# In-degree count: one wide matmul per group of four items, with the bucket one-hots built directly in the reversed group order

A Trainium2 kernel in raw Bass, reviewed for correctness before it was run.

## The reference

~~~python
import numpy as np
import jax
import jax.numpy as jnp
def _softmax(x, axis=-1):
    return jax.nn.softmax(x, axis=axis)
def _gelu(x):
    return jax.nn.gelu(x, approximate=True)
def _silu(x):
    return jax.nn.silu(x)
def _sigmoid(x):
    return jax.nn.sigmoid(x)
def _layernorm(x, axis=-1, eps=1e-05):
    m = jnp.mean(x, axis=axis, keepdims=True)
    v = jnp.var(x, axis=axis, keepdims=True)
    return (x - m) / jnp.sqrt(v + eps)
def _scatter_add(tgt, idx, src, axis=0):
    return tgt.at[idx].add(src)
def _segment_sum(src, seg, n):
    return jax.ops.segment_sum(src, seg, n)
kernel_name = 'mk_gnn_preln_d2_gnn_r32_a3cde5'
def setup_inputs(seed: int=0):
    np.random.seed(seed)
    _w = jnp.asarray
    def _rec_inputs():
        import jax
        import jax.numpy as jnp
        _gk = jax.random.key(seed)
        x = 0.0003989 + 1 * jax.random.normal(jax.random.fold_in(_gk, 1), (3125, 128), jnp.float32)
        src = jax.random.randint(jax.random.fold_in(_gk, 2), (100000,), 0, 3125, jnp.int32)
        dst = jax.random.randint(jax.random.fold_in(_gk, 3), (100000,), 0, 3125, jnp.int32)
        _o = jnp.argsort(dst, stable=True)
        src = src[_o]
        dst = dst[_o]
        edge_weight = jax.random.uniform(jax.random.fold_in(_gk, 13), (100000,), jnp.float32, 0.0, 0.999999)
        return (x, src, dst, edge_weight)
    x, src, dst, edge_weight = _rec_inputs()
    def _L0_gnn_setup():
        import jax, jax.numpy as jnp
        import numpy as np
        N = 50000
        E_RAND = 25000
        D_IN = 128
        H = 8
        HD = 16
        D_OUT = H * HD
        D_FF = 4 * D_OUT
        HOP = 5
        ALPHA = 0.15
        SLOPE = 0.2
        EPS = 1e-05
        def _layer_norm(x, g, b):
            mu = jnp.mean(x, axis=-1, keepdims=True)
            var = jnp.var(x, axis=-1, keepdims=True)
            return (x - mu) * jax.lax.rsqrt(var + EPS) * g + b
        key = jax.random.key(seed)
        ks = jax.random.split(key, 10)
        src_r = jax.random.randint(ks[0], (E_RAND,), 0, N)
        dst_r = jax.random.randint(ks[1], (E_RAND,), 0, N)
        loop = jnp.arange(N)
        src = jnp.concatenate([src_r, loop])
        dst = jnp.concatenate([dst_r, loop])
        feat = jax.random.normal(ks[2], (N, D_IN), dtype=jnp.float32)
        s = 0.05
        return {'feat': feat, 'src': src, 'dst': dst, 'ln1_g': jnp.ones((D_IN,), jnp.float32), 'ln1_b': jnp.zeros((D_IN,), jnp.float32), 'W_head': jax.random.normal(ks[3], (D_OUT, D_IN), jnp.float32) * s, 'W_tail': jax.random.normal(ks[4], (D_OUT, D_IN), jnp.float32) * s, 'W_ent': jax.random.normal(ks[5], (D_OUT, D_IN), jnp.float32) * s, 'attn': jax.random.normal(ks[6], (1, H, HD), jnp.float32) * s, 'ln2_g': jnp.ones((D_OUT,), jnp.float32), 'ln2_b': jnp.zeros((D_OUT,), jnp.float32), 'W_ff1': jax.random.normal(ks[7], (D_FF, D_OUT), jnp.float32) * s, 'b_ff1': jnp.zeros((D_FF,), jnp.float32), 'W_ff2': jax.random.normal(ks[8], (D_OUT, D_FF), jnp.float32) * s, 'b_ff2': jnp.zeros((D_OUT,), jnp.float32)}
    _L0_gnn_all = _L0_gnn_setup()
    _L0_gnn_in = {k: v for k, v in _L0_gnn_all.items() if k in ('ln1_g', 'ln1_b', 'W_head', 'W_tail', 'W_ent', 'attn', 'ln2_g', 'ln2_b', 'W_ff1', 'b_ff1', 'W_ff2', 'b_ff2')}
    del _L0_gnn_all
    def _L1_gnn_setup():
        import jax, jax.numpy as jnp
        import numpy as np
        N = 50000
        E = 50000
        F = 128
        def _gcn_norm(src, dst, w, n):
            loops = jnp.arange(n, dtype=src.dtype)
            src_a = jnp.concatenate([src, loops])
            dst_a = jnp.concatenate([dst, loops])
            w_a = jnp.concatenate([w, jnp.ones((n,), w.dtype)])
            deg = jax.ops.segment_sum(w_a, dst_a, num_segments=n)
            dinv = jnp.where(deg > 0, jax.lax.rsqrt(deg), 0.0)
            norm = dinv[src_a] * w_a * dinv[dst_a]
            return (src_a, dst_a, norm)
        def _gcn_conv(x, src_a, dst_a, norm, W, b, n):
            h = x @ W
            msg = h[src_a] * norm[:, None]
            out = jax.ops.segment_sum(msg, dst_a, num_segments=n)
            return out + b
        key = jax.random.key(seed)
        ks = jax.random.split(key, 10)
        s = 1.0 / np.sqrt(F)
        return {'x': jax.random.normal(ks[0], (N, F), jnp.float32), 'edge_index': jax.random.randint(ks[1], (2, E), 0, N, dtype=jnp.int64), 'edge_attr': jax.random.uniform(ks[2], (E,), jnp.float32), 'W0': jax.random.normal(ks[3], (F, F), jnp.float32) * s, 'b0': jnp.zeros((F,), jnp.float32), 'W1': jax.random.normal(ks[4], (F, F), jnp.float32) * s, 'b1': jnp.zeros((F,), jnp.float32), 'W2': jax.random.normal(ks[5], (F, F), jnp.float32) * s, 'b2': jnp.zeros((F,), jnp.float32)}
    _L1_gnn_all = _L1_gnn_setup()
    _L1_gnn_in = {k: v for k, v in _L1_gnn_all.items() if k in ('W0', 'b0', 'W1', 'b1', 'W2', 'b2')}
    del _L1_gnn_all
    return {'x': x, 'src': src, 'dst': dst, 'edge_weight': edge_weight, 'L0_gnn_ln1_g': _L0_gnn_in['ln1_g'], 'L0_gnn_ln1_b': _L0_gnn_in['ln1_b'], 'L0_gnn_W_head': _L0_gnn_in['W_head'], 'L0_gnn_W_tail': _L0_gnn_in['W_tail'], 'L0_gnn_W_ent': _L0_gnn_in['W_ent'], 'L0_gnn_attn': _L0_gnn_in['attn'], 'L0_gnn_ln2_g': _L0_gnn_in['ln2_g'], 'L0_gnn_ln2_b': _L0_gnn_in['ln2_b'], 'L0_gnn_W_ff1': _L0_gnn_in['W_ff1'], 'L0_gnn_b_ff1': _L0_gnn_in['b_ff1'], 'L0_gnn_W_ff2': _L0_gnn_in['W_ff2'], 'L0_gnn_b_ff2': _L0_gnn_in['b_ff2'], 'L1_gnn_W0': _L1_gnn_in['W0'], 'L1_gnn_b0': _L1_gnn_in['b0'], 'L1_gnn_W1': _L1_gnn_in['W1'], 'L1_gnn_b1': _L1_gnn_in['b1'], 'L1_gnn_W2': _L1_gnn_in['W2'], 'L1_gnn_b2': _L1_gnn_in['b2']}
def reference(x, src, dst, edge_weight, L0_gnn_ln1_g, L0_gnn_ln1_b, L0_gnn_W_head, L0_gnn_W_tail, L0_gnn_W_ent, L0_gnn_attn, L0_gnn_ln2_g, L0_gnn_ln2_b, L0_gnn_W_ff1, L0_gnn_b_ff1, L0_gnn_W_ff2, L0_gnn_b_ff2, L1_gnn_W0, L1_gnn_b0, L1_gnn_W1, L1_gnn_b1, L1_gnn_W2, L1_gnn_b2):
    import jax
    import jax.numpy as jnp
    def _L0_gnn_ref(feat, src, dst, ln1_g, ln1_b, W_head, W_tail, W_ent, attn, ln2_g, ln2_b, W_ff1, b_ff1, W_ff2, b_ff2):
        import jax, jax.numpy as jnp
        import numpy as np
        N = 50000
        E_RAND = 25000
        D_IN = 128
        H = 8
        HD = 16
        D_OUT = H * HD
        D_FF = 4 * D_OUT
        HOP = 5
        ALPHA = 0.15
        SLOPE = 0.2
        EPS = 1e-05
        def _layer_norm(x, g, b):
            mu = jnp.mean(x, axis=-1, keepdims=True)
            var = jnp.var(x, axis=-1, keepdims=True)
            return (x - mu) * jax.lax.rsqrt(var + EPS) * g + b
        n = feat.shape[0]
        h = _layer_norm(feat, ln1_g, ln1_b)
        fh = (h @ W_head.T).reshape(n, H, HD)
        ft = (h @ W_tail.T).reshape(n, H, HD)
        fe = (h @ W_ent.T).reshape(n, H, HD)
        e = jax.nn.leaky_relu(fh[src] * ft[dst], SLOPE)
        e = jnp.einsum('ehd,xhd->eh', e, attn)
        deg = jax.ops.segment_sum(jnp.ones_like(dst, dtype=feat.dtype), dst, num_segments=n)
        log_in = jnp.log(deg)
        e = e * log_in[dst][:, None] / HD
        emax = jax.ops.segment_max(e, dst, num_segments=n)
        ex = jnp.exp(e - emax[dst])
        esum = jax.ops.segment_sum(ex, dst, num_segments=n)
        a = ex / esum[dst]
        feat0 = fe
        f = feat0
        for _ in range(HOP):
            msg = f[src] * a[:, :, None]
            agg = jax.ops.segment_sum(msg, dst, num_segments=n)
            f = (1.0 - ALPHA) * agg + ALPHA * feat0
        rst = f + feat.reshape(n, H, HD)
        rst = rst.reshape(n, D_OUT)
        x = _layer_norm(rst, ln2_g, ln2_b)
        ff = jax.nn.relu(x @ W_ff1.T + b_ff1) @ W_ff2.T + b_ff2
        return ff + rst
    def _L1_gnn_ref(x, edge_index, edge_attr, W0, b0, W1, b1, W2, b2):
        import jax, jax.numpy as jnp
        import numpy as np
        N = 50000
        E = 50000
        F = 128
        def _gcn_norm(src, dst, w, n):
            loops = jnp.arange(n, dtype=src.dtype)
            src_a = jnp.concatenate([src, loops])
            dst_a = jnp.concatenate([dst, loops])
            w_a = jnp.concatenate([w, jnp.ones((n,), w.dtype)])
            deg = jax.ops.segment_sum(w_a, dst_a, num_segments=n)
            dinv = jnp.where(deg > 0, jax.lax.rsqrt(deg), 0.0)
            norm = dinv[src_a] * w_a * dinv[dst_a]
            return (src_a, dst_a, norm)
        def _gcn_conv(x, src_a, dst_a, norm, W, b, n):
            h = x @ W
            msg = h[src_a] * norm[:, None]
            out = jax.ops.segment_sum(msg, dst_a, num_segments=n)
            return out + b
        n = x.shape[0]
        src, dst = (edge_index[0], edge_index[1])
        src_a, dst_a, norm = _gcn_norm(src, dst, edge_attr, n)
        h = jax.nn.relu(_gcn_conv(x, src_a, dst_a, norm, W0, b0, n))
        h = jax.nn.relu(_gcn_conv(h, src_a, dst_a, norm, W1, b1, n))
        return _gcn_conv(h, src_a, dst_a, norm, W2, b2, n)
    edge_index = jnp.stack([src, dst])
    h = jnp.maximum(_layernorm(x, axis=-1), 0.0)
    x = x + _L0_gnn_ref(h, src, dst, L0_gnn_ln1_g, L0_gnn_ln1_b, L0_gnn_W_head, L0_gnn_W_tail, L0_gnn_W_ent, L0_gnn_attn, L0_gnn_ln2_g, L0_gnn_ln2_b, L0_gnn_W_ff1, L0_gnn_b_ff1, L0_gnn_W_ff2, L0_gnn_b_ff2)
    h = jnp.maximum(_layernorm(x, axis=-1), 0.0)
    x = x + _L1_gnn_ref(h, edge_index, edge_weight, L1_gnn_W0, L1_gnn_b0, L1_gnn_W1, L1_gnn_b1, L1_gnn_W2, L1_gnn_b2)
    return x
_drawn_inputs = setup_inputs
def setup_inputs(seed=0):
    import zlib
    import numpy as np
    out = dict(_drawn_inputs(seed))
    spreads = {'L0_gnn_ln1_g': (1.0, 0.6),
     'L0_gnn_ln1_b': (0.0, 0.1),
     'L0_gnn_ln2_g': (1.0, 0.2),
     'L0_gnn_ln2_b': (0.0, 0.282),
     'L0_gnn_b_ff1': (0.0, 0.1),
     'L0_gnn_b_ff2': (0.0, 0.1),
     'L1_gnn_b0': (0.0, 0.269),
     'L1_gnn_b1': (0.0, 0.1),
     'L1_gnn_b2': (0.0, 0.1)}
    factors = {'edge_weight': 48.759, 'L0_gnn_W_head': 8.0, 'L0_gnn_W_tail': 8.0, 'L0_gnn_attn': 8.0}
    for name, (base, spread) in spreads.items():
        noise = np.random.default_rng([zlib.crc32(name.encode()), seed]).standard_normal(out[name].shape)
        drawn = base * np.exp(spread * noise) if base else spread * noise
        out[name] = jnp.asarray(drawn.astype(out[name].dtype))
    for name, factor in factors.items():
        out[name] = (out[name] * factor).astype(out[name].dtype)
    return out
~~~

## The kernel before

This version passed the check below.

Parts that the change does not touch are left out, as marked.

~~~python
from contextlib import ExitStack
import concourse.bass as bass
from concourse import mybir
F32 = mybir.dt.float32
BF16 = mybir.dt.bfloat16
I32 = mybir.dt.int32
ALU = mybir.AluOpType
ACT = mybir.ActivationFunctionType
AX = mybir.AxisListType
P = 128
N_NODES = 3125
N_EDGES = 100000
F = 128
BN = 125
NB = N_NODES // BN
HEADS, HD = 8, 16
D_FF = 4 * F
FFC = D_FF // P
HOPS, ALPHA, SLOPE, EPS = 5, 0.15, 0.2, 1e-5
LAYERS = 3
TILES = -(-N_EDGES // P)
CHUNKS = 16
ITEM_COUNT = N_EDGES // P + NB
G = 4
SLOTS = 4
PER_ITER = G * SLOTS
ITEMS = -(-ITEM_COUNT // PER_ITER) * PER_ITER
ITERS = ITEMS // PER_ITER
GROUPS = ITERS * SLOTS
CI = ITEMS // CHUNKS
L = CI * P
KB = -(-ITEMS // P)
BANK = 512
BPB = BANK // F
BANKS = -(-NB // BPB)
BIG = 1e30
PAD_ITEMS = ITEMS - ITEM_COUNT
FULL_ITERS = ITERS - PAD_ITEMS
assert PAD_ITEMS < CI and CI == ITERS
AHEAD = SLOTS - 1
TABLES = HOPS - 1
WN = 5
WINDOWS = N_NODES // WN
WPB = BN // WN
WIN_ITEM_COUNT = N_EDGES // P + WINDOWS
BG = 2
BUILD_HOPS = HOPS - 1
KW = -(-WIN_ITEM_COUNT // P)
WIN_ITEMS = KW * P
BUILD_ITERS = WIN_ITEMS // (BUILD_HOPS * SLOTS * BG)
CELL = NB * WN
ROW = P
WIN_SPARE = SLOTS * BG
RING = 5
assert FULL_ITERS < BUILD_ITERS < ITERS
assert WINDOWS * WN == N_NODES and WPB * WN == BN and BUILD_ITERS * BUILD_HOPS * SLOTS * BG == WIN_ITEMS
NEXT_BANK = (5, 6, 5, 6, 7)
assert NB % RING == 0 and len(NEXT_BANK) == RING
KEY = 32
assert KEY > NB
ROUND = 1.5 * 2.0 ** 23
PROJ_BATCHES = -(-NB // BANKS)
SCANS = 4
EXP_PARTS = 3
RADIX_BITS = 6
RADIX = 1 << RADIX_BITS
SORT_PASSES = 2
assert N_NODES + BN < RADIX ** SORT_PASSES
W_SUMS = (NB + 1) * F
MASKS = 8
assert PER_ITER == CHUNKS and ITEMS % CHUNKS == 0 and CHUNKS * HEADS == P and NB * BN == N_NODES
assert W_SUMS + NB + 1 <= BANKS * BANK and BANKS < 8
def bank_buckets(k):
    return k * BPB, min(NB, (k + 1) * BPB)
def gnn_stack(nc, a, out):
    ctx = ExitStack()
    with ctx:
        def sb(name, shape, dt=F32):
            return ctx.enter_context(nc.sbuf_tensor(name, shape, dt))
        def sem(name):
            return ctx.enter_context(nc.semaphore(name))
        def dram(name, shape, dt=F32):
            return nc.dram_tensor(name, shape, dt, kind="Internal").ap()
# ... lines 84 to 95 left out
        ps = ctx.enter_context(nc.psum_tensor("ps", [P, 8 * BANK], F32))
        def bank(k, n=BANK):
            return ps[:, k * BANK:k * BANK + n]
        small = bank(7)
        h0 = sb("h0", [P, NB, F])
        fe_a = sb("fe_a", [P, NB, F])
# ... lines 102 to 111 left out
        ones = sb("ones", [P, P])
        zeros = sb("zeros", [1, BANK])
        raw = sb("raw", [P, WIN_ITEMS])
        w_raw = raw[:, 0:3 * F].rearrange("p (k f) -> p k f", f=F)
# ... lines 116 to 130 left out
        target = sb("target", [1, WIN_ITEMS], I32)
        w_deg = sb("w_deg", [P, NB])
        log_deg = sb("log_deg", [P, NB])
        dinv = sb("dinv", [P, NB])
        stat = sb("stat", [P, 4, NB])
        thr = sb("thr", [P, 3, NB + 1])
        disorder = sb("disorder", [P, 1], I32)
        thr_i = sb("thr_i", [P, NB + 1], I32)
        item_f = sb("item_f", [P, 4, KB])
        item_t = sb("item_t", [P, KB], I32)
        item_b = sb("item_b", [P, KB], I32)
        ge = sb("ge", [P, KB, NB])
        ge_rev = sb("ge_rev", [P, KB, NB])
        anti = sb("anti", [P, P])
        ends = sb("ends", [P, 4])
        rows = sb("rows", [1, 4, HEADS, CHUNKS])
        carry = sb("carry", [1, 5, HEADS * CHUNKS])
        carry_col = sb("carry_col", [P, 4])
        U = sb("U", [P, 3 * L])
        gap = sb("gap", [P, L + 2], BF16)
        e_sc, fw, bw = (U[:, k * L:(k + 1) * L] for k in range(3))
        key = bw
        at = [0]
        def part(n):
            at[0] += n
            assert at[0] <= 3 * L
# ... lines 157 to 160 left out
        turned_flat = part(NB * BN)
        hT = turned_flat
        hot_t = turned_flat[0:BN, 0:2 * G * P].rearrange("p (s g e) -> p s g e", s=2, g=G)
        ga_flat = part(SLOTS * G * 2 * F)
        ga_wide = ga_flat.rearrange("p (s g f) -> p s g f", s=SLOTS, g=G)
        ga = ga_flat.rearrange("p (s n) -> p s n", s=SLOTS)[:, :, 0:G * F].rearrange("p s (g f) -> p s g f", g=G)
        ffa = ga_flat[:, 0:FFC * BPB * BN].rearrange("p (c n) -> p c n", c=FFC)
        hot_flat = part(SLOTS * G * BN)
        hot = hot_flat.rearrange("p (s g f) -> p s g f", s=SLOTS, g=G)
        hot_b = hot_flat[:, 0:SLOTS * G * BN // 2].bitcast(BF16).rearrange("p (s f g) -> p s f g", s=SLOTS, g=G)
        iota_g = hT[:, 0:BN * G // 2].bitcast(BF16).rearrange("p (f g) -> p f g", g=G)
        dloc_b = hT[:, BN * G // 2:BN * G // 2 + KB * P // 2].bitcast(BF16)
        item_deg = ex_it[:].rearrange("p i h -> p (i h)")[:, 0:KB * BN].rearrange("p (k n) -> p k n", k=KB)
        dst_all = ga_flat[:, 0:TILES].bitcast(I32)
        dst_next = hT[:, TILES:2 * TILES].bitcast(I32)
        dst_allf = hT[:, 0:TILES]
        dst_allw = hT[:, 2 * TILES:3 * TILES]
        row_raw = [node[k].rearrange("p b f -> p (b f)")[:, 0:KB * P].rearrange("p (k e) -> p k e", e=P)
                   for k in range(3)]
        row_i = [row_raw[0].bitcast(I32), row_raw[1].bitcast(I32), row_raw[2]]
        row_f = [node[k].rearrange("p b f -> p (b f)")[:, KB * P:2 * KB * P].rearrange("p (k e) -> p k e", e=P)
                 for k in range(3)]
        sort_at = [0]
        def sort_part(*shape):
            n = shape[0] if len(shape) == 1 else shape[0] * shape[1]
# ... lines 186 to 278 left out
        hots_ready = sem("hots_ready")
        hots_used = sem("hots_used")
        item_degs = sem("item_degs")
        item_degs_out = sem("item_degs_out")
        degs_ready = sem("degs_ready")
        hot_turned = sem("hot_turned")
# ... lines 285 to 295 left out
        sort_summed = sem("sort_summed")
        sort_hot = sem("sort_hot")
        sort_prefix = sem("sort_prefix")
        sort_link = sem("sort_link")
        sort_ranked = sem("sort_ranked")
        sort_begun = sem("sort_begun")
        sort_moved = sem("sort_moved")
        sort_split = sem("sort_split")
        begun = sem("begun")
        got = [sem(f"got{k}") for k in range(SLOTS)]
        zeros_set = sem("zeros_set")
        slide_set = sem("slide_set")
        reversed_ = sem("reversed_")
        scores_done = sem("scores_done")
        tails_out = sem("tails_out")
        sums_out = sem("sums_out")
        gcn_done = sem("gcn_done")
        msgs_ready = sem("msgs_ready")
        groups_done = sem("groups_done")
        step_link = sem("step_link")
        var_ready = sem("var_ready")
        std_ready = sem("std_ready")
        logs_ready = sem("logs_ready")
        h_ready = sem("h_ready")
        turned = sem("turned")
# ... lines 321 to 362 left out
        WIN_COUNT_AT, WIN_GATHER_AT, WIN_ROWS_AT, WIN_TURN_AT = 8, 14, 22, 26
        WHY_BOUNDED = "a count of the NB bounds at or below the item"
# ... lines 365 to 373 left out
        LOADS = 3 + 3 + LAYERS + 6 + LAYERS
        block = ctx.enter_context(nc.Block())
        @block.sync
        def _(sp):
# ... lines 378 to 436 left out
            for c in range(CHUNKS):
                sp.dma_start(key[c * HEADS:(c + 1) * HEADS, :].rearrange("p (r e) -> p r e", e=P),
                             chunks[c].partition_broadcast(HEADS)).then_inc(key_in, 16)
            sp.wait_ge(exp_out, -(-CI // BPB))
            sp.dma_start(x_sb[0:BN], nodes_of(a["x"])).then_inc(x_again, 16)
            sp.wait_ge(win_out, 32)
# ... lines 443 to 446 left out
            with sp.Fori(0, ITERS) as r:
                for k in range(SLOTS):
                    sp.wait_ge(groups_done, r * SLOTS + (k + 1))
                    sp.dma_start(ga[:, k], edge_fe[:, bass.ds(item_of(r, k), G), :]).then_inc(loaded[k], 16)
            for k in range(SLOTS):
                sp.sem_inc(acc_out[k], 16 * BG)
# ... lines 453 to 504 left out
        def _(pool):
            pool.memset(ident[:], 0.0).then_inc(masks_set, 1)
            pool.wait_ge(masks_set, 1)
            pool.affine_select(out=ident[:], in_=ident[:], compare_op=ALU.not_equal, fill=1.0, base=0,
                               pattern=[[-1, P]], channel_multiplier=1).then_inc(masks_set, 1)
            pool.iota(iota_p[:], pattern=[[1, P]], base=0, channel_multiplier=0,
                      allow_small_or_imprecise_dtypes=True).then_inc(masks_set, 1)
            pool.iota(item_t[:], pattern=[[P, KB]], base=0, channel_multiplier=1).then_inc(masks_set, 1)
            pool.iota(thr[:, 0, :], pattern=[[1, NB + 1]], base=1, channel_multiplier=0,
                      allow_small_or_imprecise_dtypes=True).then_inc(masks_set, 1)
            pool.iota(step5[:], pattern=[[WN, WPB]], base=WN - 1, channel_multiplier=-1,
                      allow_small_or_imprecise_dtypes=True).then_inc(masks_set, 1)
            pool.iota(win_it[:], pattern=[[P, KW]], base=0, channel_multiplier=1,
                      allow_small_or_imprecise_dtypes=True).then_inc(masks_set, 1)
            pool.memset(slide[:], 0.0).then_inc(masks_set, 1)
            pool.wait_ge(masks_set, MASKS)
            pool.memset(slide[:, P - 1:P], 1.0).then_inc(slide_set, 1)
            pool.wait_ge(order_known, 1)
            with pool.If(pool.value_load(disorder[0:1, 0:1], min_val=0, max_val=TILES * P) != 0):
                pool.iota(s_iota, pattern=[[1, RADIX]], base=0, channel_multiplier=0,
                          allow_small_or_imprecise_dtypes=True).then_inc(sort_masks, 1)
                pool.memset(s_lower, 1.0).then_inc(sort_masks, 1)
                pool.wait_ge(sort_masks, 2)
                pool.affine_select(out=s_lower, in_=s_lower, compare_op=ALU.is_gt, fill=0.0, base=0,
                                   pattern=[[1, P]], channel_multiplier=-1).then_inc(sort_masks, 1)
                for n in range(SORT_PASSES):
                    with pool.Fori(0, TILES) as r:
# ... lines 532 to 568 left out
            pool.wait_ge(wrow_in, 16)
            pool.wait_ge(exp_out, -(-CI // BPB))
            chain(g.memset(win_acc, 0.0))
            chain(g.memset(win_same[:, 0:1], 0.0))
# ... lines 573 to 590 left out
        def _(act):
# ... lines 592 to 594 left out
            def turn_out(n):
                for k in range(BANKS):
                    b0, b1 = bank_buckets(k)
                    act.wait_ge(turned, n * BANKS + k + 1)
                    nc.scalar.copy(hT[:, b0 * BN:b1 * BN], bank(k, (b1 - b0) * BN)).then_inc(turned_out, 1)
            def stage_group(r, k, ahead=0):
                to = (k + ahead) % SLOTS
                nc.scalar.copy(stage[:, to, :], src_it[:, bass.ds(item_of(r, k, ahead), G)]).then_inc(staged, 1)
            def stage_pass(s):
                with act.Fori(0, ITERS) as r:
                    for k in range(SLOTS):
                        act.wait_ge(groups_done, r * SLOTS + (s * GROUPS + k + 1))
                        stage_group(r, k)
            std(1)
            std(2)
            turn_out(0)
            for q in range(PROJ_BATCHES):
                b0, b1 = q * BANKS, min(NB, (q + 1) * BANKS)
                act.wait_ge(proj_done, q + 1)
                for col, to in ((0, na), (2, x_sb)):
                    nc.scalar.copy(to[0:BN, b0:b1, :], proj_view(b1 - b0, col)).then_inc(proj_out, 1)
            act.wait_ge(items_ready, 1)
            for k in range(AHEAD):
                stage_group(0, k)
            act.wait_ge(item_degs, 1)
            nc.scalar.copy(item_deg, ps[:, 0:KB * BANK].rearrange("p (k n) -> p k n", n=BANK)[:, :, 0:BN]
                           ).then_inc(item_degs_out, 1)
            act.wait_ge(logs_ready, 1)
            nc.scalar.activation(log_deg[0:BN], log_deg[0:BN], ACT.Ln).then_inc(logs_ready, 1)
            def score_groups(r0, r1):
                with act.Fori(r0, r1) as r:
                    for k in range(SLOTS):
                        act.wait_ge(hot_turned, r * SLOTS + (k + 1))
                        nc.scalar.copy(hot_t[:, k % 2], bank(k % 2)[0:BN].rearrange("p (g e) -> p g e", g=G)
                                       ).then_inc(hot_t_out, 1)
                        act.wait_ge(scores_done, r * SLOTS + (SLOTS + k))
                        act.wait_ge(stored[(k + AHEAD) % SLOTS], r * 16 + 16)
                        stage_group(r, k, AHEAD)
            score_groups(0, WIN_TURN_AT)
            for n in range(4):
                act.wait_ge(win_turned, n + 1)
                nc.scalar.copy(win_rows[n], ps[:, 4 * BANK:4 * BANK + WIN_ITEMS]).then_inc(win_cols, 1)
            score_groups(WIN_TURN_AT, ITERS)
            act.wait_ge(key_free, 1)
            act.wait_ge(win_out, 32)
            for n in range(-(-CI // BPB)):
                j0, j1 = n * BPB, min(CI, (n + 1) * BPB)
                act.wait_ge(score_turned, n + 1)
                nc.scalar.copy(e_sc[:, j0 * P:j1 * P], bank(n % BANKS, (j1 - j0) * P)).then_inc(score_out, 1)
            for n in range(EXP_PARTS):
                act.wait_ge(shifted, n + 1)
                w = L // EXP_PARTS
                nc.scalar.activation(e_sc[:, n * w:(n + 1) * w], e_sc[:, n * w:(n + 1) * w],
                                     ACT.Exp).then_inc(exps_ready, 1)
            act.wait_ge(exp_out, -(-CI // BPB))
            for s in range(1, HOPS):
                stage_pass(s)
# ... lines 652 to 675 left out
        def _(pe):
            def clear(banks):
                for k in banks:
                    nc.tensor.matmul(bank(k), zeros[:, 0:P], zeros[:], start=True, stop=False, skip_group_check=True)
# ... lines 680 to 682 left out
            def sum_groups(s, r0, r1, building):
                with pe.Fori(r0, r1) as r:
                    for k in range(SLOTS):
                        if building:
                            pe.wait_ge(prod_ready, r * SLOTS + (steps_before(s) + k + 1))
                            pe.wait_ge(acc_ready, r * SLOTS + (steps_before(s) + k + 1))
                            for j in range(BG):
                                mm = nc.tensor.matmul(ps[:, 7 * BANK + j * CELL:7 * BANK + (j + 1) * CELL],
                                                      hot_p[:, k % 2, j, :], prod[:, k % 2, j, :],
                                                      start=True, stop=True)
                            mm.then_inc(cell_sums, 1)
                        pe.wait_ge(msgs_ready, r * (2 * SLOTS) + (msgs_before(s) + 2 * (k + 1)))
                        for j, b in enumerate(buckets_of(pe, item_of(r, k))):
# ... lines 696 to 699 left out
                            mm = nc.tensor.matmul(ps[0:BN, bass.ds(b * F, F)], hot[:, k, j, :], ga[:, k, j, :],
                                                  start=False, stop=False, skip_group_check=True)
                        mm.then_inc(groups_done, 1)
            def turn(n, rows_):
                pe.wait_ge(h_ready, n + 1)
# ... lines 705 to 711 left out
            pe.sem_inc(hots_used, SLOTS)
            pe.wait_ge(masks_set, MASKS)
            pe.wait_ge(zeros_set, 3)
            pe.wait_ge(counted, 1)
            nc.tensor.matmul(small[:, 0:NB + 1], ones[:], thr[:, 1, :], start=True, stop=True).then_inc(summed, 1)
            pe.wait_ge(order_known, 1)
            with pe.If(pe.value_load(disorder[0:1, 0:1], min_val=0, max_val=TILES * P) != 0):
# ... lines 719 to 728 left out
            for k in range(3):
                nc.tensor.transpose(bank(0)[:, k * F:(k + 1) * F], w_raw[:, k, :], ident[:])
            for c in range(FFC):
                nc.tensor.transpose(bank(1)[:, c * P:(c + 1) * P], ff1_raw[:, c, :], ident[:])
            for c in range(FFC):
                t = nc.tensor.transpose(bank(2)[:, c * F:(c + 1) * F], ff2_raw[:, c * P:(c + 1) * P], ident[:])
            t.then_inc(weights_turned, 1)
            pe.wait_ge(weights_ready, 3)
            pe.wait_ge(rows_ready, 2)
            for v in range(3):
# ... lines 739 to 741 left out
                for k in range(KB):
                    t = nc.tensor.transpose(bank(k, P), rows_[:, k, :], ident[:])
                t.then_inc(rows_turned, 1)
            turn(0, na)
            pe.wait_ge(turned_out, BANKS)
            for q in range(PROJ_BATCHES):
                b0, b1 = q * BANKS, min(NB, (q + 1) * BANKS)
                if q:
                    pe.wait_ge(proj_out, 2 * q)
                    pe.wait_ge(tails_out, 2 * q)
                for b in range(b0, b1):
                    mm = nc.tensor.matmul(bank(b - b0, 3 * F)[0:BN], hT[:, b * BN:(b + 1) * BN], w_qkv[:],
                                          start=True, stop=True)
                mm.then_inc(proj_done, 1)
            pe.wait_ge(proj_out, 2 * PROJ_BATCHES)
            pe.wait_ge(tails_out, 2 * PROJ_BATCHES)
            pe.wait_ge(slide_set, 1)
            nc.tensor.matmul(small[:, 0:KB * NB], anti[:], ge[:].rearrange("p k b -> p (k b)"), start=True,
                             stop=True).then_inc(reversed_, 1)
            clear(range(KB))
            per_block = P // PER_ITER
            for kb in range(KB):
                with pe.Fori(0, min(per_block, ITERS - kb * per_block)) as r:
                    for k in range(SLOTS):
                        pe.wait_ge(hots_ready, r * SLOTS + (kb * per_block * SLOTS + k + 1))
                        for j in range(G):
                            mm = nc.tensor.matmul(bank(kb, BN), slide[:, bass.ds(r * PER_ITER + (k * G + j), P)],
                                                  hot_b[:, k, :, j],
                                                  start=False, stop=False, skip_group_check=True)
                        mm.then_inc(hots_used, 1)
            pe.drain().then_inc(item_degs, 1)
            pe.wait_ge(item_degs_out, 1)
            for k in range(KB):
                mm = nc.tensor.matmul(small[0:BN, 0:NB], item_deg[:, k, :], ge_rev[:, k, :], start=(k == 0),
                                      stop=(k == KB - 1))
            mm.then_inc(degs_ready, 1)
            pe.wait_ge(scaled, 1)
            pe.wait_ge(bucket_in, 16)
            def score_groups(r0, r1):
                with pe.Fori(r0, r1) as r:
                    for k in range(SLOTS):
                        pe.wait_ge(msgs_ready, r * SLOTS + (k + 1))
                        for j in range(G):
                            t = nc.tensor.transpose(bank(k % 2)[0:BN, j * P:(j + 1) * P], hot[:, k, j, :], ident[:])
                        t.then_inc(hot_turned, 1)
                        buckets = buckets_of(pe, item_of(r, k))
                        pe.wait_ge(hot_t_out, r * SLOTS + (k + 1))
                        pe.wait_ge(scores_done, r * SLOTS + (SLOTS + k - 1))
                        for j, b in enumerate(buckets):
                            mm = nc.tensor.matmul(bank(2 + k % 2)[:, j * F:(j + 1) * F], hot_t[:, k % 2, j, :],
                                                  nb_pad[0:BN, bass.ds(b, 1), :].rearrange("p b f -> p (b f)"),
                                                  start=True, stop=True)
                        mm.then_inc(tails_ready, 1)
            score_groups(0, WIN_COUNT_AT)
            pe.wait_ge(win_counted, 1)
# ... lines 797 to 801 left out
            for n in range(4):
# ... lines 803 to 805 left out
                for k in range(KW):
                    t = nc.tensor.transpose(ps[:, 4 * BANK + k * P:4 * BANK + (k + 1) * P],
                                            win_rows[n][:, k * P:(k + 1) * P], ident[:])
                t.then_inc(win_turned, 1)
            score_groups(WIN_TURN_AT, ITERS)
            pe.wait_ge(scores_done, SLOTS + GROUPS)
            by_chunk = ex_it[:].rearrange("p (j c) h -> p j (c h)", c=CHUNKS)
            for n in range(-(-CI // BPB)):
# ... lines 814 to 827 left out
            for n in range(-(-CI // BPB)):
                pe.wait_ge(shares_ready, -(-min(CI, (n + 1) * BPB) * EXP_PARTS // CI))
                if n == 0:
                    pe.wait_ge(score_out, -(-CI // BPB))
                if n >= BANKS:
                    pe.wait_ge(exp_out, n - BANKS + 1)
# ... lines 834 to 836 left out
                t.then_inc(exp_turned, 1)
            pe.wait_ge(exp_out, -(-CI // BPB))
            for n in range(HOPS):
                if n:
# ... lines 841 to 845 left out
            for q in range(BANKS):
# ... lines 847 to 856 left out
                for b in range(b0, b1):
                    for c in range(FFC):
                        mm = nc.tensor.matmul(bank(4 + q % 2)[0:BN, (b - b0) * F:(b - b0 + 1) * F],
                                              ffa[:, c, (b - b0) * BN:(b - b0 + 1) * BN], ff2_t[:, c, :],
                                              start=(c == 0), stop=(c == FFC - 1))
                mm.then_inc(ff2_done, 1)
            turn(2, na)
            for k in range(BANKS):
                pe.wait_ge(turned_out, 2 * BANKS + k + 1)
                b0, b1 = bank_buckets(k)
                for b in range(b0, b1):
                    mm = nc.tensor.matmul(bank(k)[0:BN, (b - b0) * F:(b - b0 + 1) * F],
                                          hT[:, b * BN:(b + 1) * BN], w_gcn[:, 0, :], start=True, stop=True)
                mm.then_inc(gcn_done, 1)
            pe.wait_ge(table_ready, 1 + BANKS)
            def next_product(n, r, u):
# ... lines 873 to 878 left out
            for n in range(LAYERS):
# ... lines 880 to 882 left out
                with pe.Fori(0, NB // RING) as r:
                    for u in range(RING):
                        pe.wait_ge(loops_in, r * RING + (n * NB + u + 1))
                        cells = cells_of(u)
                        for b in range(NB):
                            mm = nc.tensor.matmul(bank(u, BN).rearrange("p (w d) -> p w d", d=WN), rows_[0:BN, b, :],
                                                  cells[:, :, b, :], start=(b == 0), stop=(b == NB - 1))
                        mm.then_inc(conv_done, 1)
                        if u:
                            next_product(n, r, u - 1)
                    next_product(n, r, RING - 1)
        @block.vector
        def _(dve):
# ... lines 896 to 900 left out
            v = nc.vector
            def tt(to, x, y, op):
                link(v.tensor_tensor(to, x, y, op))
            def layernorm(to, x, scratch, n):
# ... lines 905 to 922 left out
            def message_pass(s):
                for r0, r1 in cut(0, FULL_ITERS, BUILD_ITERS, ITERS) if s else cut(0, ITERS):
                    message_groups(s, r0, r1, s > 0 and r0 < BUILD_ITERS)
                dve.wait_ge(groups_done, SLOTS + (s + 1) * GROUPS)
            def build_factors(s, r, k):
                i = win_item(s, r, k)
                v.tensor_tensor(hot_p[:, k % 2], win_p[:, bass.ds(i, BG)].unsqueeze(2).to_broadcast([P, BG, P]),
                                iota_p[:].unsqueeze(1).to_broadcast([P, BG, P]), ALU.is_equal)
                v.tensor_tensor(hot_bk[:, k % 2], win_b[:, bass.ds(i, BG)].unsqueeze(2).to_broadcast([P, BG, NB]),
                                iota_bn[:, 0:NB].unsqueeze(1).to_broadcast([P, BG, NB]),
                                ALU.is_equal).then_inc(build_link, 1)
                for j in range(BG):
                    v.tensor_scalar(hot_d[:, k % 2, j, :], iota_bn[:, 0:WN], win_dd[:, bass.ds(win_item(s, r, k, j), 1)],
# ... lines 936 to 973 left out
            def sort_edges():
# ... lines 975 to 985 left out
                for n in range(SORT_PASSES):
# ... lines 987 to 999 left out
                    STEPS = 8 + 4 * (n == 0)
                    with dve.Fori(0, TILES) as r:
# ... lines 1002 to 1005 left out
                        v.tensor_tensor(s_hot, s_iota, s_digit[:, bass.ds(r, 1)].to_broadcast([P, RADIX]),
                                        ALU.is_equal).then_inc(sort_hot, 1)
                        step(v.tensor_copy(s_move, edges[:, bass.ds(r, 1), :].rearrange("p t c -> p (t c)")))
                        dve.wait_ge(sort_prefix, r + (n * TILES + 1))
# ... lines 1010 to 1039 left out
            v.memset(nb_pad[:, NB, :], 0.0).then_inc(zeros_set, 1)
            dve.wait_ge(masks_set, MASKS)
            dve.wait_ge(dst_in, 32)
            link(v.tensor_scalar(step5[:], step5[:], 0.0, None, ALU.is_ge))
            link(v.tensor_copy(dst_allf, dst_all))
            link(v.scalar_tensor_tensor(out=nb_.rearrange("p b f -> p (b f)")[:, 0:TILES], in0=dst_allf, scalar=0.0,
                                        in1=dst_next, op0=ALU.add, op1=ALU.is_gt, accum_out=thr[:, 1, NB:NB + 1]))
            for b in range(NB):
                link(v.tensor_scalar(nb_.rearrange("p b f -> p (b f)")[:, 0:TILES], dst_allf, float(BN * (b + 1)),
                                     0.0, ALU.is_lt, ALU.add, accum_out=thr[:, 1, b:b + 1]))
            dve.sem_inc(counted, 1)
            dve.wait_ge(summed, 1)
            v.tensor_copy(disorder[:], small[:, NB:NB + 1]).then_inc(order_known, 1)
            dve.wait_ge(order_known, 1)
            with dve.If(dve.value_load(disorder[0:1, 0:1], min_val=0, max_val=TILES * P) != 0):
                sort_edges()
            link(v.tensor_copy(thr_i[:], small[:, 0:NB + 1]))
            link(v.tensor_scalar(thr_i[:], thr_i[:], P.bit_length() - 1, None, ALU.arith_shift_right))
            link(v.tensor_copy(thr[:, 2, :], thr_i[:]))
            tt(thr[:, 2, :], thr[:, 2, :], thr[:, 0, :], ALU.add)
            link(v.tensor_scalar(thr[:, 0, :], thr[:, 0, :], -1.0, None, ALU.add))
            link(v.tensor_scalar(item_b[:], item_t[:], CHUNKS - 1, None, ALU.bitwise_and))
            link(v.tensor_scalar(item_t[:], item_t[:], CHUNKS.bit_length() - 1, None, ALU.arith_shift_right))
            link(v.tensor_copy(item_f[:, 1, :], item_b[:]))
            link(v.tensor_copy(item_f[:, 2, :], item_t[:]))
            link(v.scalar_tensor_tensor(out=item_f[:, 0, :], in0=item_f[:, 1, :], scalar=float(CI),
                                        in1=item_f[:, 2, :], op0=ALU.mult, op1=ALU.add))
            tt(ge[:], item_f[:, 0, :].unsqueeze(2).to_broadcast([P, KB, NB]),
               thr[:, 2, 0:NB].unsqueeze(1).to_broadcast([P, KB, NB]), ALU.is_ge)
            link(v.tensor_reduce(item_f[:, 1, :], ge[:], AX.X, ALU.add))
            tt(item_f[:, 2, :], item_f[:, 0, :], item_f[:, 1, :], ALU.subtract)
            link(v.tensor_copy(item_b[:], item_f[:, 1, :]))
            link(v.tensor_scalar(item_f[:, 3, :], item_f[:, 1, :], float(BN), None, ALU.mult))
            v.tensor_scalar(item_t[:], item_f[:, 2, :], float(TILES - 1), None, ALU.min).then_inc(tiles_known, 1)
            link(v.tensor_copy(anti[:], ident[:, ::-1]))
            tt(ge[:], item_f[:, 1, :].unsqueeze(2).to_broadcast([P, KB, NB]),
               thr[:, 0, 0:NB].unsqueeze(1).to_broadcast([P, KB, NB]), ALU.is_equal)
            dve.wait_ge(weights_turned, 1)
            v.tensor_copy(w_qkv[:], bank(0, 3 * F)).then_inc(weights_ready, 1)
            v.tensor_copy(ff1_t[:], bank(1)).then_inc(weights_ready, 1)
            v.tensor_copy(ff2_t[:].rearrange("p c f -> p (c f)"), bank(2)).then_inc(weights_ready, 1)
            dve.wait_ge(rows_in, 3 * KB * 16)
            v.tensor_copy(row_f[0], row_i[0]).then_inc(rows_ready, 1)
            v.tensor_tensor(row_f[2], row_i[1], item_f[:, 3, :].unsqueeze(2).to_broadcast([P, KB, P]),
                            ALU.subtract).then_inc(rows_ready, 1)
            v.scalar_tensor_tensor(out=row_f[1], in0=row_i[1], scalar=float(KEY), op0=ALU.mult,
                                   in1=item_f[:, 1, :].unsqueeze(2).to_broadcast([P, KB, P]),
                                   op1=ALU.add).then_inc(rows_ready, 1)
            turned_rows = ps[:, 0:KB * BANK].rearrange("p (k n) -> p k n", n=BANK)[:, :, 0:P]
            for n, to in enumerate((src_it[:], dloc[:], w_it[:])):
                dve.wait_ge(rows_turned, n + 1)
# ... lines 1091 to 1096 left out
            layernorm(na, h0, nb_, 2)
            tt(na[0:BN], na[0:BN], over_nodes(G1), ALU.mult)
            v.tensor_tensor(na[0:BN], na[0:BN], over_nodes(B1), ALU.add).then_inc(h_ready, 1)
            dve.wait_ge(turned_out, BANKS)
            for q in range(PROJ_BATCHES):
                b0, b1 = q * BANKS, min(NB, (q + 1) * BANKS)
                dve.wait_ge(proj_out, 2 * (q + 1))
                v.tensor_copy(nb_[0:BN, b0:b1, :], proj_view(b1 - b0, 1)).then_inc(tails_out, 1)
                v.tensor_scalar(fe_a[0:BN, b0:b1, :], proj_view(b1 - b0, 2), ALPHA, None,
                                ALU.mult).then_inc(tails_out, 1)
            dve.wait_ge(tails_out, 2 * PROJ_BATCHES)
            dve.sem_inc(table_ready, 1)
            dve.wait_ge(reversed_, 1)
            link(v.tensor_copy(ge_rev[:].rearrange("p k b -> p (k b)"), small[:, 0:KB * NB]))
            link(v.tensor_copy(iota_g, iota_bn.unsqueeze(2).to_broadcast([P, BN, G])))
            link(v.tensor_copy(dloc_b, dloc[:]))
            with dve.Fori(0, ITERS) as r:
                for k in range(SLOTS):
                    dve.wait_ge(hots_used, r * SLOTS + (k + 1))
                    v.tensor_tensor(hot_b[:, k], dloc_b[:, bass.ds(item_of(r, k), G)].unsqueeze(1).to_broadcast([P, BN, G]),
                                    iota_g, ALU.is_equal).then_inc(hots_ready, 1)
            dve.wait_ge(degs_ready, 1)
            v.tensor_scalar(log_deg[0:BN], small[0:BN, 0:NB], 1.0, None, ALU.max).then_inc(logs_ready, 1)
            link(v.tensor_copy(deg_n[0:BN], small[0:BN, 0:NB]))
            dve.wait_ge(logs_ready, 2)
            link(v.tensor_scalar(log_deg[0:BN], log_deg[0:BN], 1.0 / HD, None, ALU.mult))
            v.tensor_tensor(nb_[0:BN, 0:NB], nb_[0:BN, 0:NB], over_f(log_deg[0:BN]), ALU.mult).then_inc(scaled, 1)
            onehots(hot, 0, 0).then_inc(msgs_ready, 1)
            def score_groups(r0, r1):
                with dve.Fori(r0, r1) as r:
                    for k in range(SLOTS):
# ... lines 1128 to 1136 left out
                        dve.wait_ge(step_link, r * (3 * SLOTS) + (3 * k + 2))
                        v.tensor_tensor(heads, heads, rowvec[:, ATTN:ATTN + 1, :].to_broadcast([P, G, F]),
                                        ALU.mult).then_inc(step_link, 1)
                        dve.wait_ge(step_link, r * (3 * SLOTS) + (3 * k + 3))
                        v.tensor_reduce(ex_it[:, bass.ds(item_of(r, k), G), :],
                                        heads.rearrange("p g (h d) -> p g h d", h=HEADS),
                                        AX.X, ALU.add).then_inc(scores_done, 1)
            score_groups(0, WIN_COUNT_AT)
            ends_at, ends_i, junk = win_tmp
# ... lines 1146 to 1168 left out
            tt(win_it[:], win_it[:], win_f[:, 0, :], ALU.subtract)
            v.tensor_scalar(win_t[:], win_it[:], float(TILES - 1), None, ALU.min).then_inc(win_known, 1)
            score_groups(WIN_COUNT_AT, WIN_ROWS_AT)
            dve.wait_ge(win_rows_in, 16 * 3 * KW)
# ... lines 1173 to 1182 left out
            for r0, r1 in cut(WIN_ROWS_AT, FULL_ITERS, ITERS):
                score_groups(r0, r1)
            dve.wait_ge(scores_done, SLOTS + GROUPS)
            for k in range(SLOTS):
                dve.wait_ge(stored[k], 16 * (ITERS + (k == SLOTS - 1)))
            dve.sem_inc(key_free, 1)
            dve.wait_ge(key_in, 16 * CHUNKS)
            link(v.memset(gap[:], 0.0))
            tt(gap[:, 1:L], key[:, 1:L], key[:, 0:L - 1], ALU.not_equal)
# ... lines 1192 to 1194 left out
            link(v.tensor_copy(ends[:, 3:4], key[:, L - 1:L]))
            dve.wait_ge(score_out, -(-CI // BPB))
            def scan_carried(n, to, gaps, data, last, back, summing=False):
                none = 0.0 if summing else -BIG
                ops = (ALU.mult, ALU.add) if summing else (ALU.add, ALU.max)
# ... lines 1200 to 1241 left out
            for n in range(-(-CI // BPB)):
                j0, j1 = n * BPB, min(CI, (n + 1) * BPB)
                dve.wait_ge(exp_turned, n + 1)
                v.tensor_copy(ex_it[:, j0 * CHUNKS:j1 * CHUNKS, :].rearrange("p i h -> p (i h)"),
                              bank(n % BANKS, (j1 - j0) * P)).then_inc(exp_out, 1)
            dve.wait_ge(exp_out, -(-CI // BPB))
            dve.sem_inc(acc_ready, 1)
            for n in range(HOPS):
# ... lines 1250 to 1323 left out
_EDGE = {"src": 0, "dst": N_NODES + BN, "edge_weight": 0}
def kernel(**inputs):
# ... lines 1326 to 1330 left out
    for name, value in inputs.items():
# ... lines 1332 to 1335 left out
        args[name] = nc.dram_tensor("in_" + name, x.shape, mybir.dt.from_np(x.dtype), kind="ExternalInput").ap()
    out = nc.dram_tensor("out_0", (N_NODES, F), F32, kind="ExternalOutput").ap()
# ... lines 1338 to 1341 left out
~~~

## The change

The degree count summed each 128-edge item's one-hot with its own matmul, and used an anti-diagonal matmul to reverse the bucket one-hots into the row order that the sliding ones column produces. This version sums the four items of a group with one 500-column matmul, so two PSUM banks hold all 204 groups instead of seven banks holding 816 items. The bucket one-hots for that layout are computed on the Vector engine from an iota that already counts backwards over partitions. The reversal matmul, its semaphore, `anti` and `ge_rev` all go away.

~~~diff
--- before.py
+++ after.py
@@ -28,8 +28,9 @@
 ITERS = ITEMS // PER_ITER
 GROUPS = ITERS * SLOTS
 CI = ITEMS // CHUNKS
 L = CI * P
+GB = -(-GROUPS // P)
 KB = -(-ITEMS // P)
 BANK = 512
 BPB = BANK // F
 BANKS = -(-NB // BPB)
@@ -66,9 +67,9 @@
 RADIX = 1 << RADIX_BITS
 SORT_PASSES = 2
 assert N_NODES + BN < RADIX ** SORT_PASSES
 W_SUMS = (NB + 1) * F
-MASKS = 8
+MASKS = 9
 assert PER_ITER == CHUNKS and ITEMS % CHUNKS == 0 and CHUNKS * HEADS == P and NB * BN == N_NODES
 assert W_SUMS + NB + 1 <= BANKS * BANK and BANKS < 8
 def bank_buckets(k):
     return k * BPB, min(NB, (k + 1) * BPB)
@@ -139,10 +140,11 @@
         item_f = sb("item_f", [P, 4, KB])
         item_t = sb("item_t", [P, KB], I32)
         item_b = sb("item_b", [P, KB], I32)
         ge = sb("ge", [P, KB, NB])
-        ge_rev = sb("ge_rev", [P, KB, NB])
-        anti = sb("anti", [P, P])
+        grp_i = sb("grp_i", [P, 2, GB * G], I32)
+        grp_f = sb("grp_f", [P, 2, GB * G])
+        grp_hot = sb("grp_hot", [P, GB * G, NB])
         ends = sb("ends", [P, 4])
         rows = sb("rows", [1, 4, HEADS, CHUNKS])
         carry = sb("carry", [1, 5, HEADS * CHUNKS])
         carry_col = sb("carry_col", [P, 4])
@@ -169,9 +171,9 @@
         hot = hot_flat.rearrange("p (s g f) -> p s g f", s=SLOTS, g=G)
         hot_b = hot_flat[:, 0:SLOTS * G * BN // 2].bitcast(BF16).rearrange("p (s f g) -> p s f g", s=SLOTS, g=G)
         iota_g = hT[:, 0:BN * G // 2].bitcast(BF16).rearrange("p (f g) -> p f g", g=G)
         dloc_b = hT[:, BN * G // 2:BN * G // 2 + KB * P // 2].bitcast(BF16)
-        item_deg = ex_it[:].rearrange("p i h -> p (i h)")[:, 0:KB * BN].rearrange("p (k n) -> p k n", k=KB)
+        item_deg = ex_it[:].rearrange("p i h -> p (i h)")[:, 0:GB * BN * G].rearrange("p (k n g) -> p k n g", k=GB, g=G)
         dst_all = ga_flat[:, 0:TILES].bitcast(I32)
         dst_next = hT[:, TILES:2 * TILES].bitcast(I32)
         dst_allf = hT[:, 0:TILES]
         dst_allw = hT[:, 2 * TILES:3 * TILES]
@@ -304,9 +306,8 @@
         begun = sem("begun")
         got = [sem(f"got{k}") for k in range(SLOTS)]
         zeros_set = sem("zeros_set")
         slide_set = sem("slide_set")
-        reversed_ = sem("reversed_")
         scores_done = sem("scores_done")
         tails_out = sem("tails_out")
         sums_out = sem("sums_out")
         gcn_done = sem("gcn_done")
@@ -515,8 +516,10 @@
             pool.iota(step5[:], pattern=[[WN, WPB]], base=WN - 1, channel_multiplier=-1,
                       allow_small_or_imprecise_dtypes=True).then_inc(masks_set, 1)
             pool.iota(win_it[:], pattern=[[P, KW]], base=0, channel_multiplier=1,
                       allow_small_or_imprecise_dtypes=True).then_inc(masks_set, 1)
+            pool.iota(grp_i[:, 0, :].rearrange("p (k g) -> p k g", g=G), pattern=[[G * P, GB], [1, G]],
+                      base=G * (P - 1), channel_multiplier=-G).then_inc(masks_set, 1)
             pool.memset(slide[:], 0.0).then_inc(masks_set, 1)
             pool.wait_ge(masks_set, MASKS)
             pool.memset(slide[:, P - 1:P], 1.0).then_inc(slide_set, 1)
             pool.wait_ge(order_known, 1)
@@ -616,10 +619,10 @@
             act.wait_ge(items_ready, 1)
             for k in range(AHEAD):
                 stage_group(0, k)
             act.wait_ge(item_degs, 1)
-            nc.scalar.copy(item_deg, ps[:, 0:KB * BANK].rearrange("p (k n) -> p k n", n=BANK)[:, :, 0:BN]
-                           ).then_inc(item_degs_out, 1)
+            nc.scalar.copy(item_deg.rearrange("p k n g -> p k (n g)"), ps[:, 0:GB * BANK].rearrange(
+                "p (k n) -> p k n", n=BANK)[:, :, 0:BN * G]).then_inc(item_degs_out, 1)
             act.wait_ge(logs_ready, 1)
             nc.scalar.activation(log_deg[0:BN], log_deg[0:BN], ACT.Ln).then_inc(logs_ready, 1)
             def score_groups(r0, r1):
                 with act.Fori(r0, r1) as r:
@@ -755,26 +758,22 @@
                 mm.then_inc(proj_done, 1)
             pe.wait_ge(proj_out, 2 * PROJ_BATCHES)
             pe.wait_ge(tails_out, 2 * PROJ_BATCHES)
             pe.wait_ge(slide_set, 1)
-            nc.tensor.matmul(small[:, 0:KB * NB], anti[:], ge[:].rearrange("p k b -> p (k b)"), start=True,
-                             stop=True).then_inc(reversed_, 1)
-            clear(range(KB))
-            per_block = P // PER_ITER
-            for kb in range(KB):
+            clear(range(GB))
+            per_block = P // SLOTS
+            for kb in range(GB):
                 with pe.Fori(0, min(per_block, ITERS - kb * per_block)) as r:
                     for k in range(SLOTS):
                         pe.wait_ge(hots_ready, r * SLOTS + (kb * per_block * SLOTS + k + 1))
-                        for j in range(G):
-                            mm = nc.tensor.matmul(bank(kb, BN), slide[:, bass.ds(r * PER_ITER + (k * G + j), P)],
-                                                  hot_b[:, k, :, j],
-                                                  start=False, stop=False, skip_group_check=True)
-                        mm.then_inc(hots_used, 1)
+                        nc.tensor.matmul(bank(kb, BN * G), slide[:, bass.ds(r * SLOTS + k, P)],
+                                         hot_b[:, k].rearrange("p f g -> p (f g)"),
+                                         start=False, stop=False, skip_group_check=True).then_inc(hots_used, 1)
             pe.drain().then_inc(item_degs, 1)
             pe.wait_ge(item_degs_out, 1)
-            for k in range(KB):
-                mm = nc.tensor.matmul(small[0:BN, 0:NB], item_deg[:, k, :], ge_rev[:, k, :], start=(k == 0),
-                                      stop=(k == KB - 1))
+            for k in range(GB * G):
+                mm = nc.tensor.matmul(small[0:BN, 0:NB], item_deg[:, k // G, :, k % G], grp_hot[:, k, :],
+                                      start=(k == 0), stop=(k == GB * G - 1))
             mm.then_inc(degs_ready, 1)
             pe.wait_ge(scaled, 1)
             pe.wait_ge(bucket_in, 16)
             def score_groups(r0, r1):
@@ -1070,11 +1069,19 @@
             tt(item_f[:, 2, :], item_f[:, 0, :], item_f[:, 1, :], ALU.subtract)
             link(v.tensor_copy(item_b[:], item_f[:, 1, :]))
             link(v.tensor_scalar(item_f[:, 3, :], item_f[:, 1, :], float(BN), None, ALU.mult))
             v.tensor_scalar(item_t[:], item_f[:, 2, :], float(TILES - 1), None, ALU.min).then_inc(tiles_known, 1)
-            link(v.tensor_copy(anti[:], ident[:, ::-1]))
-            tt(ge[:], item_f[:, 1, :].unsqueeze(2).to_broadcast([P, KB, NB]),
-               thr[:, 0, 0:NB].unsqueeze(1).to_broadcast([P, KB, NB]), ALU.is_equal)
+            link(v.tensor_scalar(grp_i[:, 1, :], grp_i[:, 0, :], CHUNKS - 1, None, ALU.bitwise_and))
+            link(v.tensor_scalar(grp_i[:, 0, :], grp_i[:, 0, :], CHUNKS.bit_length() - 1, None, ALU.arith_shift_right))
+            link(v.tensor_copy(grp_f[:], grp_i[:]))
+            link(v.scalar_tensor_tensor(out=grp_f[:, 0, :], in0=grp_f[:, 1, :], scalar=float(CI),
+                                        in1=grp_f[:, 0, :], op0=ALU.mult, op1=ALU.add))
+            by_group = [P, GB * G, NB]
+            tt(grp_hot[:], grp_f[:, 0, :].unsqueeze(2).to_broadcast(by_group),
+               thr[:, 2, 0:NB].unsqueeze(1).to_broadcast(by_group), ALU.is_ge)
+            link(v.tensor_reduce(grp_f[:, 1, :], grp_hot[:], AX.X, ALU.add))
+            tt(grp_hot[:], grp_f[:, 1, :].unsqueeze(2).to_broadcast(by_group),
+               thr[:, 0, 0:NB].unsqueeze(1).to_broadcast(by_group), ALU.is_equal)
             dve.wait_ge(weights_turned, 1)
             v.tensor_copy(w_qkv[:], bank(0, 3 * F)).then_inc(weights_ready, 1)
             v.tensor_copy(ff1_t[:], bank(1)).then_inc(weights_ready, 1)
             v.tensor_copy(ff2_t[:].rearrange("p c f -> p (c f)"), bank(2)).then_inc(weights_ready, 1)
@@ -1105,10 +1112,8 @@
                 v.tensor_scalar(fe_a[0:BN, b0:b1, :], proj_view(b1 - b0, 2), ALPHA, None,
                                 ALU.mult).then_inc(tails_out, 1)
             dve.wait_ge(tails_out, 2 * PROJ_BATCHES)
             dve.sem_inc(table_ready, 1)
-            dve.wait_ge(reversed_, 1)
-            link(v.tensor_copy(ge_rev[:].rearrange("p k b -> p (k b)"), small[:, 0:KB * NB]))
             link(v.tensor_copy(iota_g, iota_bn.unsqueeze(2).to_broadcast([P, BN, G])))
             link(v.tensor_copy(dloc_b, dloc[:]))
             with dve.Fori(0, ITERS) as r:
                 for k in range(SLOTS):
~~~

## The check

The check is the build for the chip, then a run in the instruction-level simulator with its race detector on. The run must end, and the outputs must be finite and agree with the reference within bounds. The ways it can end:

A. it passes
B. a data race: two accesses to the same memory (SBUF, PSUM or DRAM) that nothing orders, a PSUM bank conflict among them
C. a semaphore race: a wait that different increments can meet, or an increment or clear that is not ordered with a wait and can change what the wait sees
D. deadlock or hang: instructions wait on each other for ever, whether the build finds the cycle, the simulator stops, or the run times out
E. NaN or inf turns up in an output or on the way
F. wrong values: finite, but they differ from the reference by more than the check allows
G. a read of memory that was never written or still holds another tile's data, or an access out of bounds
H. the build refuses the kernel: no space, an operand or instruction that the hardware rules do not allow, or a check of the builder such as low-precision accumulation
I. the chip stops the program with an error

## The review, before the run

Constants: ITEMS = 816, ITERS = CI = 51, GROUPS = 204, GB = 2, KB = 7, BN*G = 500.

**Row order.** Column P-1 of `slide` is ones, so `slide[:, bass.ds(r * SLOTS + k, P)]` puts its ones in output row 127 - (4r+k). Row p of bank kb therefore holds group 128kb + 127 - p, whose items are 512kb + 508 - 4p + g. The iota has steps `[G * P, GB], [1, G]`, base 4·127 and channel multiplier -4, which is the same expression. Its values run from 0 to 1023. The largest slide offset is 31·4+3 = 127, as before.

**Item to bucket.** The code takes `& 15` and `>> 4`, then low·CI + high, matching the `item_f` path. The `is_ge` count against `thr[:, 2]` and the `is_equal` against `thr[:, 0]` also match. `thr` is final by then. Items 806 to 815 get bucket 25, so their one-hot is empty. Rows for groups 204 to 255 get arbitrary one-hots, but no group writes their PSUM rows. `clear(range(GB))` zeroes those rows over all 128 partitions and 512 columns, so they contribute nothing and nothing unwritten is read.

**Layout.** `hot_b[:, k]` is contiguous (f, g), so PSUM column f·4+g matches `item_deg` as (k n g). The 500 columns fit one bank, within the limit in the Trainium skill's PSUM page. The copy is [P, 2, 500] on both sides. `item_deg` takes 1000 of the 6528 columns of `ex_it`. `grp_hot` index kb·G+g pairs with `item_deg[:, k // G, :, k % G]`. That stationary operand has a step of four fp32 elements along the free dimension, which is a legal access pattern. The start and stop flags cover exactly 8 matmuls.

**Semaphores.**
- `masks_set`: Pool now makes nine increments before its own wait, and MASKS is 9. DVE waits for all nine before it reads `grp_i`.
- `hots_ready`: 51·4 = 204 increments. PE loops 32 and then 19 trips, with targets 4r + 128kb + k + 1, ending at 204.
- `hots_used`: 4 initial increments plus one per matmul. DVE's target 4r+k+1 means that the matmul on that slot in trip r-1 has completed.
- `item_degs`, `item_degs_out` and `degs_ready` keep their order. DVE's later writes to `hot` and `ex_it` come after `degs_ready`.

**The removed wait.** This deserves the least trust: `dve.wait_ge(reversed_, 1)` stood before `iota_g` and `dloc_b` overwrite `hT`, which PE reads for the projections. The order survives. The last projection increments `proj_done`; ACT waits for it and increments `proj_out`; DVE waits `proj_out >= 2 * (q + 1)` for every batch. DVE also waited for `turned_out`, so ACT's writes to `hT` are finished.

**PSUM.** PE waits for all of `proj_out` and `tails_out` before it clears banks 0 and 1. Bank 7 (`small`) was last read by DVE long before `hots_ready`, which PE has waited for. Banks 2 to 6 are no longer zeroed here. The visible later users start their own groups or write whole regions by transposes, apart from the `start=False` matmuls of `sum_groups`, which come after a `clear(range(BANKS))` of their own, so they do not need that zero.

**DVE chain.** Each new step goes through `link` or `tt`. The in-place shift, the reuse of `grp_f[:, 1, :]` and the overwrite of `grp_hot` after its reduction are therefore ordered. This matters because the skill's Vector engine page says DVE's drain does not make a same-engine read after a write safe. `grp_hot` reaches PE through later DVE increments.

**Space and numerics.** The new tensors take 928 bytes per partition and the removed ones 1212. One-hots are exact in bf16 and sums of at most 128 are exact in fp32.

**Residual doubt.** Code left out could still use `anti`, `ge_rev` or the old final content of `ge`, or could alias columns 875 to 999 of `ex_it`. Nothing shown does.

Chances: A 91%, B 2.5%, C 0.5%, D 0.5%, E 0.5%, F 2%, G 1%, H 1.5%, I 0.5%.

Forecast: A

## The result

The version passed the check.

## Which parts matter

Each of these was run through the same check:

- the change without its part at lines 173 to 308 (from `item_deg = ex_it[:].rearrange("p i h -> p (i h)")[:, 0:KB * BN].rearra`) of the kernel before: was refused by the build ("ValueError: Input dims and shape must have the same length. input_dims = [["p"], ["k"], ["n"], ["g"]], input_shape = [128, 7, 125] /   line 1344, in kernel: gnn_stack(nc, args, out) /   line 594, in gnn_stack: @block.scalar")
- the change without its part at lines 519 to 621 (from `pool.memset(slide[:], 0.0).then_inc(masks_set, 1)`) of the kernel before: was refused by the build ("AssertionError: tensor_copy free size mismatch: AP[0] has 1000 elements per partition, AP[1] has 875 elements per partition /   line 1341, in kernel: gnn_stack(nc, args, out) /   line 591, in gnn_stack: @block.scalar")

## Why

The version passed, so the two index maps agree and the shorter set of waits still orders every shared buffer the simulator saw.

**Reversed group order.** `slide[:, bass.ds(r * SLOTS + k, P)]` puts the column of ones at output row 127 - (4r + k) of the current bank. Row p of bank kb thus holds group 128·kb + 127 - p. The iota, with `base=G * (P - 1), channel_multiplier=-G` and steps `[[G * P, GB], [1, G]]`, gives 512·kb + 508 - 4p + g, which is item g of that group. With the multiplier +G, degrees would go to the wrong buckets, and wrong values would be expected (not run).

**Item to bucket.** The low four bits are taken into `grp_i[:, 1, :]` before `grp_i[:, 0, :]` is shifted in place, and each step is linked. Swapping those two lines would lose the low bits (not run).

**Unused rows.** There are 204 groups and 256 rows. The 52 spare rows have arbitrary one-hots in `grp_hot`. `clear(range(GB))` zeroes both banks over 128 rows, and each later matmul adds only zeros to rows outside its own group. The spare rows of `item_deg` are therefore zero and add nothing.

**Column layout.** `hot_b[:, k]` is laid out (f, g), so PSUM column f·4 + g reaches `item_deg` as `"p (k n g) -> p k n g"`. The last matmuls read it as `item_deg[:, k // G, :, k % G]`. Both left-out runs touch this seam. With the old three-dimensional view the build stopped on the rearrange, naming `input_shape = [128, 7, 125]`. With the old copy in ACT it stopped on 1000 elements against 875. The view and the copy must change together.

**Trip counts.** `per_block = P // SLOTS` is 32, so PE makes 32 and then 19 trips of four matmuls, 204 in all, one per `hots_ready` increment. Left at `P // PER_ITER`, the two loops would make 16 trips, or 64 matmuls. `hots_used` would end at 68. DVE's wait for 69, in trip 17 counted from 0, would never be met (not run).

**`masks_set`.** Pool now makes nine increments before `pool.wait_ge(masks_set, MASKS)`, and MASKS is 9. The second left-out run also lacked the new iota, so only eight increments were left against waits for nine. That would have hung, but the build refused it first, so the hang was not run.

**The removed wait.** `dve.wait_ge(reversed_, 1)` stood before DVE writes `iota_g` and `dloc_b` into `hT`. PE reads `hT` in the projections. The last matmul of each batch increments `proj_done`, ACT waits for that before the copies that increment `proj_out`, and DVE waits for `proj_out` at `2 * (q + 1)` in every batch. By the fourth batch all reads of `hT` are finished. Without that chain, removing the wait would have let DVE overwrite a matmul operand (not run).

**PSUM reuse.** PE waits for all of `proj_out` and `tails_out` before it clears banks 0 and 1. ACT reads them only after `pe.drain().then_inc(item_degs, 1)`. The first matmul into `small` for the degrees comes after `item_degs_out`.

**What the evidence does not settle.** Both left-out runs ended in the build. They say nothing about the removed wait, the row order or the counts, which rest on the full pass and on reading the code. Lines left out above could hold further ordering that also protects these buffers.

## On a chip

No chip run is shown, so the speed the change aims at is not measured. On written bits, the Trainium skill's PSUM page says a matmul with `first_mm` clears the bits, not the data, of its bank over the quadrants it writes and overwrites its outputs, so `clear(range(GB))` should remove stale state on a chip too, if `start=True` sets that flag. That the remaining semaphores are enough under real engine timing rests on the code and the simulator's race detector alone.

## The review in hindsight

The forecast was right. The deciding step was the removed wait, which the review called the place of least trust. It did not stop at the missing semaphore but followed `proj_done` through ACT's `proj_out` to DVE's `proj_out >= 2 * (q + 1)`, and so showed that the reads of `hT` were over. Working the slide row and the iota out to the same expression closed the main risk of wrong values.

One sentence is loose: "no group writes their PSUM rows". Every matmul writes all 128 rows of its bank; the spare rows receive zeros because `slide` is zero away from its single column of ones. The conclusion holds, but it needs both that and the clear. A second loose sentence is "Items 806 to 815 get bucket 25": 806 to 815 are values of low·CI + high, and in the iota's numbering those items are 671, 687 and so on in steps of 16 up to 815.

Its residual doubt about `anti`, `ge_rev` and the old content of `ge` is answered by the pass.

## What to carry to other kernels

When a semaphore is removed together with the instruction that signalled it, list every buffer the old wait happened to protect and find the chain that still orders each one. When a reduction is regrouped, write the row index of the producer and of the lookup table as formulas and compare them, spare rows included. Recount the loop trips and the constant that waits compare against whenever items per instruction or the number of set-up instructions change. A tile's view and the copy that fills it have to change together: both runs with one side left old were refused by the build.
